# A change to a kernel

A Trainium2 kernel in Tile for eight cores. Each change is traced through the code before it is run; then its result is given, and at the end why.

## The inputs

From the reference program:

~~~python
kernel_name = 'mk_sandwich_d1_jaxref_r4_e464f4'
def setup_float32(seed: int=0):
    np.random.seed(seed)
    _w = jnp.asarray
    def _L0_attn_setup():
        import jax, jax.numpy as jnp
        import numpy as np
        EPS = 1e-06
        N_HEADS = 16
        def _stable_softmax(x):
            x_max = jax.lax.stop_gradient(jnp.max(x, axis=-1, keepdims=True))
            exp_x = jnp.exp(jnp.clip(x - x_max, -50.0, 50.0))
            return exp_x / (jnp.sum(exp_x, axis=-1, keepdims=True) + EPS)
        key = jax.random.key(0)
        k1, k2, k3 = jax.random.split(key, 3)
        B, S, D = (2, 512, 256)
        x = jax.random.normal(k1, (B, S, D), dtype=jnp.float32)
        Wqkv = jax.random.normal(k2, (3 * D, D), dtype=jnp.float32) * 0.02
        Wout = jax.random.normal(k3, (D, D), dtype=jnp.float32) * (0.02 / np.sqrt(2))
        return {'x': x, 'Wqkv': Wqkv, 'Wout': Wout}
    _L0_attn_in = _L0_attn_setup()
    def _L0_ffn_setup():
        import jax, jax.numpy as jnp
        import numpy as np
        D_IN, D_HID = (256, 1024)
        def _ternary(key, shape):
            return jax.random.randint(key, shape, -1, 2).astype(jnp.float32)
        def _tlin(x, w, s):
            return jnp.einsum('bsi,oi->bso', x, w) * s
        key = jax.random.key(0)
        ks = jax.random.split(key, 12)
        inv = lambda fan: 1.0 / np.sqrt(fan).astype(np.float32)
        return {'x': jax.random.normal(ks[0], (4, 512, D_IN), dtype=jnp.float32), 'w1_w': _ternary(ks[1], (D_HID, D_IN)), 'w1_s': jax.random.uniform(ks[2], (D_HID,), dtype=jnp.float32) * inv(D_IN), 'w2_w': _ternary(ks[3], (D_HID, D_IN)), 'w2_s': jax.random.uniform(ks[4], (D_HID,), dtype=jnp.float32) * inv(D_IN), 'h1_w': _ternary(ks[5], (D_HID, D_HID)), 'h1_s': jax.random.uniform(ks[6], (D_HID,), dtype=jnp.float32) * inv(D_HID), 'h2_w': _ternary(ks[7], (D_HID, D_HID)), 'h2_s': jax.random.uniform(ks[8], (D_HID,), dtype=jnp.float32) * inv(D_HID), 'w3_w': _ternary(ks[9], (D_IN, D_HID)), 'w3_s': jax.random.uniform(ks[10], (D_IN,), dtype=jnp.float32) * inv(D_HID)}
    _L0_ffn_in = _L0_ffn_setup()
    _d = {'L0_attn_x': _L0_attn_in['x'], 'L0_attn_Wqkv': _L0_attn_in['Wqkv'], 'L0_attn_Wout': _L0_attn_in['Wout'], 'L0_ffn_w1_w': _L0_ffn_in['w1_w'], 'L0_ffn_w1_s': _L0_ffn_in['w1_s'], 'L0_ffn_w2_w': _L0_ffn_in['w2_w'], 'L0_ffn_w2_s': _L0_ffn_in['w2_s'], 'L0_ffn_h1_w': _L0_ffn_in['h1_w'], 'L0_ffn_h1_s': _L0_ffn_in['h1_s'], 'L0_ffn_h2_w': _L0_ffn_in['h2_w'], 'L0_ffn_h2_s': _L0_ffn_in['h2_s'], 'L0_ffn_w3_w': _L0_ffn_in['w3_w'], 'L0_ffn_w3_s': _L0_ffn_in['w3_s']}
    _x0 = _d['L0_attn_x']
    _d['L0_attn_x'] = jax.random.normal(jax.random.fold_in(jax.random.key(0), 1), (4, 1024, 256), dtype=_x0.dtype)
    del _x0
    return _d
def setup_inputs():
    return {k: jnp.asarray(v).astype(jnp.bfloat16) for k, v in setup_float32(0).items()}
~~~

## The kernel

This version passes the check below.

~~~python
import concourse.bass as bass
import concourse.tile as tile
from concourse import mybir
BF = mybir.dt.bfloat16
F32 = mybir.dt.float32
ALU = mybir.AluOpType
ACT = mybir.ActivationFunctionType
PSUM = bass.MemoryType.PSUM
def input_shard_spec():
    return {"L0_attn_x": (("core_a", "core_b"), None, None)}
def kernel(tc, ins, outs):
    nc = tc.nc
    x = ins["L0_attn_x"]
    out = outs[0]
    import contextlib
    with contextlib.ExitStack() as es:
        cp = es.enter_context(tc.tile_pool(name="const", bufs=1))
        wk = es.enter_context(tc.tile_pool(name="work", bufs=2))
        pp = es.enter_context(tc.tile_pool(name="pt", bufs=4))
        ps_s = es.enter_context(tc.tile_pool(name="ps_s", bufs=2, space=PSUM))
        ps_av = es.enter_context(tc.tile_pool(name="ps_av", bufs=1, space=PSUM))
        ps_m = es.enter_context(tc.tile_pool(name="ps_m", bufs=3, space=PSUM))
        body(tc, nc, ins, out, x, cp, wk, pp, ps_s, ps_av, ps_m)
def body(tc, nc, ins, out, x, cp, wk, pp, ps_s, ps_av, ps_m):
    pid = nc.sync.partition_id()
    half = pid % 2
    xs = cp.tile([128, 8, 256], BF, name="xs")
    xf = x[0, :, :]
    own = nc.sync.snap(half * 512)
    oth = nc.sync.snap(512 - half * 512)
    nc.sync.dma_start(out=xs[:, 0:4, :], in_=xf[bass.ds(own, 512), :].rearrange("(t p) d -> p t d", p=128))
    nc.sync.dma_start(out=xs[:, 4:8, :], in_=xf[bass.ds(oth, 512), :].rearrange("(t p) d -> p t d", p=128))
    def wT(name, rows, cols):
        t = cp.tile([128, cols // 128, rows], BF, name=name + "T")
        nc.sync.dma_start_transpose(out=t[:], in_=ins[name][:, :])
        return t
    wqkvT = wT("L0_attn_Wqkv", 768, 256)
    woT = wT("L0_attn_Wout", 256, 256)
    w1T = wT("L0_ffn_w1_w", 1024, 256)
    w2T = wT("L0_ffn_w2_w", 1024, 256)
    h1T = wT("L0_ffn_h1_w", 1024, 1024)
    h2T = wT("L0_ffn_h2_w", 1024, 1024)
    w3T = wT("L0_ffn_w3_w", 256, 1024)
    srow = cp.tile([32, 128], BF, name="srow")
    for i, n in enumerate(["w1_s", "w2_s", "h1_s", "h2_s"]):
        nc.scalar.dma_start(out=srow[i * 8:(i + 1) * 8, :], in_=ins["L0_ffn_" + n][:].rearrange("(m p) -> m p", p=128))
    w3s = cp.tile([128, 256], BF, name="w3s")
    nc.scalar.dma_start(out=w3s[:], in_=ins["L0_ffn_w3_s"][:].unsqueeze(0).to_broadcast([128, 256]))
    ident = cp.tile([128, 128], BF, name="ident")
    nc.gpsimd.memset(ident[:], 1.0)
    nc.gpsimd.affine_select(out=ident[:], in_=ident[:], compare_op=ALU.is_equal, fill=0.0, base=0, pattern=[[-1, 128]], channel_multiplier=1)
    msk = cp.tile([128, 2, 4], F32, name="msk")
    nc.gpsimd.memset(msk[:], 1.0)
    nc.gpsimd.affine_select(out=msk[:], in_=msk[:], compare_op=ALU.is_ge, fill=0.0, base=0, pattern=[[-64, 2], [-16, 4]], channel_multiplier=1)
    nc.gpsimd.affine_select(out=msk[:], in_=msk[:], compare_op=ALU.is_ge, fill=0.0, base=15, pattern=[[64, 2], [16, 4]], channel_multiplier=-1)
    m4 = cp.tile([128, 4], F32, name="m4")
    nc.gpsimd.tensor_tensor(out=m4[:], in0=msk[:, 0, :], in1=msk[:, 1, :], op=ALU.add)
    mhalf = cp.tile([128, 8], F32, name="mhalf")
    nc.gpsimd.memset(mhalf[:], -0.5)
    def rstd_of(mv, n, tag):
        ve = wk.tile([128, n], F32, name="ve" + tag)
        nc.gpsimd.tensor_scalar(out=ve[:], in0=mv[:, :, 1], scalar1=1e-5, scalar2=None, op0=ALU.add)
        r = wk.tile([128, n], F32, name="r" + tag)
        nc.gpsimd.tensor_tensor(out=r[:], in0=ve[:], in1=mhalf[:, 0:n], op=ALU.pow)
        return r
    mv1 = cp.tile([128, 8, 2], F32, name="mv1")
    for t in range(8):
        st = wk.tile([128, 6], F32, name="st")
        nc.vector.bn_stats(out=st[:], in_=xs[:, t, :])
        nc.vector.bn_aggr(out=mv1[:, t, :], in_=st[:])
    xT = cp.tile([128, 2, 1024], BF, name="xT")
    for hf in range(2):
        r1 = rstd_of(mv1[:, hf * 4:(hf + 1) * 4, :], 4, "1")
        pT = ps_m.tile([128, 2, 512], BF, name="pm")
        for i in range(4):
            t = hf * 4 + i
            xn = wk.tile([128, 256], BF, name="xn")
            nc.vector.tensor_scalar(out=xn[:], in0=xs[:, t, :], scalar1=mv1[:, t, 0:1], scalar2=r1[:, i:i + 1], op0=ALU.subtract, op1=ALU.mult)
            for d in range(2):
                nc.tensor.transpose(out=pT[:, d, i * 128:(i + 1) * 128], in_=xn[:, d * 128:(d + 1) * 128], identity=ident[:])
        nc.vector.tensor_copy(out=xT[:, :, hf * 512:(hf + 1) * 512], in_=pT[:])
    pS = ps_m.tile([128, 32], BF, name="pm")
    nc.tensor.transpose(out=pS[:], in_=srow[:], identity=ident[0:32, 0:32])
    sc = cp.tile([128, 4, 8], F32, name="sc")
    nc.vector.tensor_copy(out=sc[:].rearrange("p a b -> p (a b)"), in_=pS[:])
    sc1h = cp.tile([128, 8], F32, name="sc1h")
    nc.gpsimd.tensor_scalar(out=sc1h[:], in0=sc[:, 0, :], scalar1=0.5, scalar2=None, op0=ALU.mult)
    s12 = cp.tile([128, 8], F32, name="s12")
    nc.gpsimd.tensor_tensor(out=s12[:], in0=sc1h[:], in1=sc[:, 1, :], op=ALU.mult)
    KT = [cp.tile([128, 1024], BF, name=f"KT{g}") for g in range(2)]
    Qm = [cp.tile([128, 4, 4, 128], BF, name=f"Qm{g}") for g in range(2)]
    V = cp.tile([128, 8, 16, 17], BF, name="V")
    nc.gpsimd.memset(V[:, :, :, 16:17], 1.0)
    for g in range(2):
        pq = ps_m.tile([128, 512], F32, name="pm")
        for d in range(2):
            nc.tensor.matmul(pq[:], lhsT=wqkvT[:, d, g * 128:(g + 1) * 128], rhs=xT[:, d, 0:512], start=d == 0, stop=d == 1)
        qt = wk.tile([128, 512], BF, name="qt")
        nc.vector.tensor_copy(out=qt[:], in_=pq[:])
        for j in range(4):
            nc.vector.tensor_scalar(out=Qm[g][:, :, j, :], in0=qt[:].rearrange("p (b q) -> p b q", q=128), scalar1=m4[:, j:j + 1], scalar2=None, op0=ALU.mult)
        for hf in range(2):
            pk = ps_m.tile([128, 512], F32, name="pm")
            for d in range(2):
                nc.tensor.matmul(pk[:], lhsT=wqkvT[:, d, 256 + g * 128:256 + (g + 1) * 128], rhs=xT[:, d, hf * 512:(hf + 1) * 512], start=d == 0, stop=d == 1)
            nc.vector.tensor_copy(out=KT[g][:, hf * 512:(hf + 1) * 512], in_=pk[:])
    for t in range(8):
        pv = ps_m.tile([128, 256], F32, name="pm")
        for d in range(2):
            nc.tensor.matmul(pv[:], lhsT=xT[:, d, t * 128:(t + 1) * 128], rhs=wqkvT[:, d, 512:768], start=d == 0, stop=d == 1)
        nc.vector.tensor_copy(out=V[:, t, :, 0:16], in_=pv[:].rearrange("p (h d) -> p h d", d=16))
    fin = cp.tile([128, 4, 256], BF, name="fin")
    def attention(b):
        av = ps_av.tile([128, 16, 17], F32, name="av")
        for kt in range(8):
            for g in range(2):
                s = ps_s.tile([128, 8, 128], F32, name="s")
                for r in range(2):
                    nc.tensor.matmul(s[:, r * 4:(r + 1) * 4, :], lhsT=KT[g][r * 64:(r + 1) * 64, kt * 128:(kt + 1) * 128],
                                     rhs=Qm[g][r * 64:(r + 1) * 64, b, :, :], start=True, stop=True)
                P = pp.tile([128, 8, 128], BF, name="P")
                nc.scalar.activation(out=P[:], in_=s[:], func=ACT.Exp, scale=0.25)
                for h in range(8):
                    H = g * 8 + h
                    nc.tensor.matmul(av[:, H, :], lhsT=P[:, h, :], rhs=V[:, kt, H, :], start=(kt == 0 and g == 0 and h == 0),
                                     stop=(kt == 7 and g == 1 and h == 7), skip_group_check=True)
        return av
    def post(b, av):
        den = wk.tile([128, 16], F32, name="den")
        nc.vector.tensor_scalar(out=den[:], in0=av[:, :, 16], scalar1=1e-6, scalar2=None, op0=ALU.add)
        rden = wk.tile([128, 16], F32, name="rden")
        nc.vector.reciprocal(out=rden[:], in_=den[:])
        o = wk.tile([128, 16, 16], BF, name="o")
        nc.vector.tensor_tensor(out=o[:], in0=av[:, :, 0:16], in1=rden[:].unsqueeze(2).to_broadcast([128, 16, 16]), op=ALU.mult)
        pT = ps_m.tile([128, 2, 128], BF, name="pm")
        of = o[:].rearrange("p h d -> p (h d)")
        for d in range(2):
            nc.tensor.transpose(out=pT[:, d, :], in_=of[:, d * 128:(d + 1) * 128], identity=ident[:])
        oT = wk.tile([128, 2, 128], BF, name="oT")
        nc.vector.tensor_copy(out=oT[:], in_=pT[:])
        pa = ps_m.tile([128, 256], F32, name="pm")
        for d in range(2):
            nc.tensor.matmul(pa[:], lhsT=oT[:, d, :], rhs=woT[:, d, :], start=d == 0, stop=d == 1)
        st = wk.tile([128, 6], F32, name="st2")
        mv = wk.tile([128, 1, 2], F32, name="mv2")
        nc.vector.bn_stats(out=st[:], in_=pa[:])
        nc.vector.bn_aggr(out=mv[:, 0, :], in_=st[:])
        r = rstd_of(mv, 1, "2")
        t = wk.tile([128, 256], F32, name="t2")
        nc.vector.tensor_scalar(out=t[:], in0=pa[:], scalar1=mv[:, 0, 0:1], scalar2=r[:, 0:1], op0=ALU.subtract, op1=ALU.mult)
        x1 = wk.tile([128, 256], F32, name="x1")
        nc.vector.tensor_tensor(out=x1[:], in0=t[:], in1=xs[:, b, :], op=ALU.add)
        st = wk.tile([128, 6], F32, name="st3")
        mv = wk.tile([128, 1, 2], F32, name="mv3")
        nc.vector.bn_stats(out=st[:], in_=x1[:])
        nc.vector.bn_aggr(out=mv[:, 0, :], in_=st[:])
        r = rstd_of(mv, 1, "3")
        xn = wk.tile([128, 256], BF, name="xn3")
        nc.vector.tensor_scalar(out=xn[:], in0=x1[:], scalar1=mv[:, 0, 0:1], scalar2=r[:, 0:1], op0=ALU.subtract, op1=ALU.mult)
        pT = ps_m.tile([128, 2, 128], BF, name="pm")
        for d in range(2):
            nc.tensor.transpose(out=pT[:, d, :], in_=xn[:, d * 128:(d + 1) * 128], identity=ident[:])
        x1T = wk.tile([128, 2, 128], BF, name="x1T")
        nc.vector.tensor_copy(out=x1T[:], in_=pT[:])
        return x1, x1T
    def ffn(b, x1, x1T):
        hT = wk.tile([128, 8, 128], BF, name="hT")
        for mh in range(4):
            p1 = ps_m.tile([128, 2, 2, 128], F32, name="pm")
            for w, W in enumerate((w1T, w2T)):
                for mi in range(2):
                    m = mh * 2 + mi
                    for d in range(2):
                        nc.tensor.matmul(p1[:, w, mi, :], lhsT=W[:, d, m * 128:(m + 1) * 128], rhs=x1T[:, d, :], start=d == 0, stop=d == 1)
            t = wk.tile([128, 2, 128], F32, name="tanh")
            for mi in range(2):
                m = mh * 2 + mi
                nc.scalar.activation(out=t[:, mi, :], in_=p1[:, 0, mi, :], func=ACT.Tanh, scale=sc1h[:, m:m + 1])
            u = wk.tile([128, 2, 128], F32, name="u")
            nc.vector.scalar_tensor_tensor(out=u[:], in0=t[:], scalar=1.0, in1=p1[:, 0, :, :], op0=ALU.add, op1=ALU.mult)
            for mi in range(2):
                m = mh * 2 + mi
                nc.vector.scalar_tensor_tensor(out=hT[:, m, :], in0=p1[:, 1, mi, :], scalar=s12[:, m:m + 1], in1=u[:, mi, :], op0=ALU.mult, op1=ALU.mult)
        cur = hT
        for li, W in enumerate((h1T, h2T)):
            nxt = wk.tile([128, 8, 128], BF, name=f"g{li}")
            for mh in range(2):
                p = ps_m.tile([128, 4, 128], F32, name="pm")
                for mi in range(4):
                    m = mh * 4 + mi
                    for k in range(8):
                        nc.tensor.matmul(p[:, mi, :], lhsT=W[:, k, m * 128:(m + 1) * 128], rhs=cur[:, k, :], start=k == 0, stop=k == 7)
                for mi in range(4):
                    m = mh * 4 + mi
                    nc.scalar.activation(out=nxt[:, m, :], in_=p[:, mi, :], func=ACT.Gelu, scale=sc[:, 2 + li, m:m + 1])
            cur = nxt
        py = ps_m.tile([128, 256], F32, name="pm")
        for k in range(8):
            nc.tensor.matmul(py[:], lhsT=cur[:, k, :], rhs=w3T[:, k, :], start=k == 0, stop=k == 7)
        y = wk.tile([128, 256], F32, name="y")
        nc.vector.tensor_tensor(out=y[:], in0=py[:], in1=w3s[:], op=ALU.mult)
        st = wk.tile([128, 6], F32, name="st4")
        mv = wk.tile([128, 1, 2], F32, name="mv4")
        nc.vector.bn_stats(out=st[:], in_=y[:])
        nc.vector.bn_aggr(out=mv[:, 0, :], in_=st[:])
        r = rstd_of(mv, 1, "4")
        t = wk.tile([128, 256], F32, name="t4")
        nc.vector.tensor_scalar(out=t[:], in0=y[:], scalar1=mv[:, 0, 0:1], scalar2=r[:, 0:1], op0=ALU.subtract, op1=ALU.mult)
        nc.vector.tensor_tensor(out=fin[:, b, :], in0=t[:], in1=x1[:], op=ALU.add)
    for b in range(4):
        av = attention(b)
        x1, x1T = post(b, av)
        ffn(b, x1, x1T)
    every = cp.tile([128, 8, 1024], BF, name="every")
    with tc.collective(replica_groups=[list(range(8))], shared_outs=[every[:]], sems=1) as cc:
        (recv,) = cc.sems
        inc = cc.remote_dma_broadcast_einops(every[:], fin[:].rearrange("p b d -> p (b d)"), remote_sem=recv, repeat="R p f -> S p R f")
        cc.wait_inc(recv, inc, acquire=[every[:]])
    o4 = out[:, :, :].flatten_outer_dims().rearrange("(r b p) d -> p r b d", p=128, b=4)
    for r in range(8):
        eng = nc.sync if r % 2 == 0 else nc.scalar
        eng.dma_start(out=o4[:, r, :, :], in_=every[:, r, :].rearrange("p (b d) -> p b d", d=256))
~~~

## The check

Each version is built for the chip and then run in the instruction-level simulator with its race detector on. The run must end, and the outputs must be finite and agree with the reference within bounds. A version can fail by a data race, a semaphore race, a deadlock, NaN or inf, wrong values, a read of memory that it has not written, or a refusal by the build. The simulator fills memory that was never written with NaN and refuses most reads of bytes that still belong to an earlier tile. Tile gives a tile its slot at its first write; tiles of one tag take their slots in the order in which the code first writes them, while other ready work may be reordered; a deadlock over slots is found when the kernel is built. The race detector takes semaphore waits and drains, with what follows from them, as order. Queue order serves between TensorE's matmuls and transposes, except in the row-tile case below; on another engine it does not order a compute instruction's write after an earlier compute instruction's read, whatever the distance. It also counts as data races, when nothing orders them, two engines on one PSUM bank and 32-partition quadrant, reads included; two matmuls from different row tiles of one tiling mode into one bank and quadrant; and two Pool instructions in which different Q7 cores both read or both write the same 16 partitions, the cores being counted from each operand's start partition. A wait on an engine's compute instruction covers its earlier compute instructions. Most reads of SBUF or PSUM bytes last written under another tensor's name are refused, padding included.

## Change 1, to the kernel above

~~~diff
--- before.py
+++ after.py
@@ -1,3 +1,4 @@
+import contextlib
 import concourse.bass as bass
 import concourse.tile as tile
 from concourse import mybir
@@ -6,217 +7,317 @@
 ALU = mybir.AluOpType
 ACT = mybir.ActivationFunctionType
 PSUM = bass.MemoryType.PSUM
+ET = mybir.EngineType
 def input_shard_spec():
     return {"L0_attn_x": (("core_a", "core_b"), None, None)}
 def kernel(tc, ins, outs):
-    nc = tc.nc
-    x = ins["L0_attn_x"]
-    out = outs[0]
-    import contextlib
     with contextlib.ExitStack() as es:
-        cp = es.enter_context(tc.tile_pool(name="const", bufs=1))
-        wk = es.enter_context(tc.tile_pool(name="work", bufs=2))
-        pp = es.enter_context(tc.tile_pool(name="pt", bufs=4))
-        ps_s = es.enter_context(tc.tile_pool(name="ps_s", bufs=2, space=PSUM))
-        ps_av = es.enter_context(tc.tile_pool(name="ps_av", bufs=1, space=PSUM))
-        ps_m = es.enter_context(tc.tile_pool(name="ps_m", bufs=3, space=PSUM))
-        body(tc, nc, ins, out, x, cp, wk, pp, ps_s, ps_av, ps_m)
-def body(tc, nc, ins, out, x, cp, wk, pp, ps_s, ps_av, ps_m):
-    pid = nc.sync.partition_id()
-    half = pid % 2
-    xs = cp.tile([128, 8, 256], BF, name="xs")
-    xf = x[0, :, :]
-    own = nc.sync.snap(half * 512)
-    oth = nc.sync.snap(512 - half * 512)
-    nc.sync.dma_start(out=xs[:, 0:4, :], in_=xf[bass.ds(own, 512), :].rearrange("(t p) d -> p t d", p=128))
-    nc.sync.dma_start(out=xs[:, 4:8, :], in_=xf[bass.ds(oth, 512), :].rearrange("(t p) d -> p t d", p=128))
-    def wT(name, rows, cols):
-        t = cp.tile([128, cols // 128, rows], BF, name=name + "T")
-        nc.sync.dma_start_transpose(out=t[:], in_=ins[name][:, :])
-        return t
-    wqkvT = wT("L0_attn_Wqkv", 768, 256)
-    woT = wT("L0_attn_Wout", 256, 256)
-    w1T = wT("L0_ffn_w1_w", 1024, 256)
-    w2T = wT("L0_ffn_w2_w", 1024, 256)
-    h1T = wT("L0_ffn_h1_w", 1024, 1024)
-    h2T = wT("L0_ffn_h2_w", 1024, 1024)
-    w3T = wT("L0_ffn_w3_w", 256, 1024)
-    srow = cp.tile([32, 128], BF, name="srow")
-    for i, n in enumerate(["w1_s", "w2_s", "h1_s", "h2_s"]):
-        nc.scalar.dma_start(out=srow[i * 8:(i + 1) * 8, :], in_=ins["L0_ffn_" + n][:].rearrange("(m p) -> m p", p=128))
-    w3s = cp.tile([128, 256], BF, name="w3s")
-    nc.scalar.dma_start(out=w3s[:], in_=ins["L0_ffn_w3_s"][:].unsqueeze(0).to_broadcast([128, 256]))
-    ident = cp.tile([128, 128], BF, name="ident")
-    nc.gpsimd.memset(ident[:], 1.0)
-    nc.gpsimd.affine_select(out=ident[:], in_=ident[:], compare_op=ALU.is_equal, fill=0.0, base=0, pattern=[[-1, 128]], channel_multiplier=1)
-    msk = cp.tile([128, 2, 4], F32, name="msk")
-    nc.gpsimd.memset(msk[:], 1.0)
-    nc.gpsimd.affine_select(out=msk[:], in_=msk[:], compare_op=ALU.is_ge, fill=0.0, base=0, pattern=[[-64, 2], [-16, 4]], channel_multiplier=1)
-    nc.gpsimd.affine_select(out=msk[:], in_=msk[:], compare_op=ALU.is_ge, fill=0.0, base=15, pattern=[[64, 2], [16, 4]], channel_multiplier=-1)
-    m4 = cp.tile([128, 4], F32, name="m4")
-    nc.gpsimd.tensor_tensor(out=m4[:], in0=msk[:, 0, :], in1=msk[:, 1, :], op=ALU.add)
-    mhalf = cp.tile([128, 8], F32, name="mhalf")
-    nc.gpsimd.memset(mhalf[:], -0.5)
-    def rstd_of(mv, n, tag):
-        ve = wk.tile([128, n], F32, name="ve" + tag)
-        nc.gpsimd.tensor_scalar(out=ve[:], in0=mv[:, :, 1], scalar1=1e-5, scalar2=None, op0=ALU.add)
-        r = wk.tile([128, n], F32, name="r" + tag)
-        nc.gpsimd.tensor_tensor(out=r[:], in0=ve[:], in1=mhalf[:, 0:n], op=ALU.pow)
-        return r
-    mv1 = cp.tile([128, 8, 2], F32, name="mv1")
-    for t in range(8):
-        st = wk.tile([128, 6], F32, name="st")
-        nc.vector.bn_stats(out=st[:], in_=xs[:, t, :])
-        nc.vector.bn_aggr(out=mv1[:, t, :], in_=st[:])
-    xT = cp.tile([128, 2, 1024], BF, name="xT")
-    for hf in range(2):
-        r1 = rstd_of(mv1[:, hf * 4:(hf + 1) * 4, :], 4, "1")
-        pT = ps_m.tile([128, 2, 512], BF, name="pm")
-        for i in range(4):
-            t = hf * 4 + i
-            xn = wk.tile([128, 256], BF, name="xn")
-            nc.vector.tensor_scalar(out=xn[:], in0=xs[:, t, :], scalar1=mv1[:, t, 0:1], scalar2=r1[:, i:i + 1], op0=ALU.subtract, op1=ALU.mult)
+        Kernel(tc, ins, outs[0], es).run()
+class Kernel:
+    def __init__(self, tc, ins, out, es):
+        self.tc, self.nc, self.ins, self.out = tc, tc.nc, ins, out
+        pool = lambda **k: es.enter_context(tc.tile_pool(**k))
+        self.cp = pool(name="const", bufs=1)
+        self.wk = pool(name="work", bufs=2)
+        self.pp = pool(name="pt", bufs=3)
+        self.ps_s = pool(name="ps_s", bufs=1, space=PSUM)
+        self.ps_av = pool(name="ps_av", bufs=1, space=PSUM)
+        self.ps_m = pool(name="ps_m", bufs=2, space=PSUM)
+    def run(self):
+        self.loads()
+        self.consts()
+        self.project()
+        self.main()
+        self.gather()
+    def loads(self):
+        nc, cp, ins = self.nc, self.cp, self.ins
+        x = ins["L0_attn_x"][0, :, :]
+        self.xs = xs = cp.tile([128, 8, 256], BF, name="xs")
+        for eng, first in ((nc.sync, True), (nc.scalar, False)):
+            half = eng.partition_id() % 2
+            off = eng.snap(half * 512 if first else 512 - half * 512)
+            t = 0 if first else 4
+            eng.dma_start(out=xs[:, t:t + 4, :], in_=x[bass.ds(off, 512), :].rearrange("(t p) d -> p t d", p=128))
+        def wT(name, rows, cols):
+            t = cp.tile([128, cols // 128, rows], BF, name=name + "T")
+            nc.sync.dma_start_transpose(out=t[:], in_=ins[name][:, :])
+            return t
+        self.wqkvT = wT("L0_attn_Wqkv", 768, 256)
+        self.woT = wT("L0_attn_Wout", 256, 256)
+        self.raw = {}
+        for n, r, c in (("w1", 1024, 256), ("w2", 1024, 256), ("h1", 1024, 1024), ("h2", 1024, 1024), ("w3", 256, 1024)):
+            self.raw[n] = wT(f"L0_ffn_{n}_w", r, c)
+        self.sb = {}
+        for n, w in (("w1", 1024), ("w2", 1024), ("h1", 1024), ("h2", 1024), ("w3", 256)):
+            t = cp.tile([128, w], BF, name="sb_" + n)
+            nc.scalar.dma_start(out=t[:], in_=ins[f"L0_ffn_{n}_s"][:].unsqueeze(0).to_broadcast([128, w]))
+            self.sb[n] = t
+    def consts(self):
+        nc, cp = self.nc, self.cp
+        self.ident = ident = cp.tile([128, 128], BF, name="ident")
+        nc.gpsimd.memset(ident[:], 1.0)
+        nc.gpsimd.affine_select(out=ident[:], in_=ident[:], compare_op=ALU.is_equal, fill=0.0, base=0, pattern=[[-1, 128]], channel_multiplier=1)
+        msk = cp.tile([128, 4, 2], F32, name="msk")
+        nc.gpsimd.memset(msk[:], 1.0)
+        nc.gpsimd.affine_select(out=msk[:], in_=msk[:], compare_op=ALU.is_ge, fill=0.0, base=0, pattern=[[-32, 4], [-16, 2]], channel_multiplier=1)
+        nc.gpsimd.affine_select(out=msk[:], in_=msk[:], compare_op=ALU.is_ge, fill=0.0, base=15, pattern=[[32, 4], [16, 2]], channel_multiplier=-1)
+        self.m2 = m2 = cp.tile([128, 2], F32, name="m2")
+        nc.gpsimd.tensor_tensor(out=msk[:, 0:2, :], in0=msk[:, 0:2, :], in1=msk[:, 2:4, :], op=ALU.add)
+        nc.gpsimd.tensor_tensor(out=m2[:], in0=msk[:, 0, :], in1=msk[:, 1, :], op=ALU.add)
+        self.mhalf = cp.tile([128, 1], F32, name="mhalf")
+        nc.gpsimd.memset(self.mhalf[:], -0.5)
+        self.eps = cp.tile([128, 1], F32, name="eps")
+        nc.gpsimd.memset(self.eps[:], 1e-5)
+    def project(self):
+        nc, cp, wk, ps = self.nc, self.cp, self.wk, self.ps_m
+        xs, W = self.xs, self.wqkvT
+        self.KT = KT = [cp.tile([128, 1024], BF, name=f"KT{g}") for g in range(2)]
+        self.Qm = Qm = [cp.tile([128, 4, 2, 128], BF, name=f"Qm{g}") for g in range(2)]
+        self.V = V = cp.tile([128, 8, 16, 17], BF, name="V")
+        nc.gpsimd.memset(V[:, :, :, 16:17], 1.0)
+        xT = [cp.tile([128, 2, 512], BF, name=f"xT{h}") for h in range(2)]
+        self.xT = xT
+        def ln(hf):
+            mv = cp.tile([128, 4, 2], F32, name=f"mv1{hf}")
+            for i in range(4):
+                st = wk.tile([128, 6], F32, name="st")
+                nc.vector.bn_stats(out=st[:], in_=xs[:, hf * 4 + i, :])
+                nc.vector.bn_aggr(out=mv[:, i, :], in_=st[:])
+            sd = wk.tile([128, 4], F32, name="sd")
+            nc.scalar.activation(out=sd[:], in_=mv[:, :, 1], func=ACT.Sqrt, bias=self.eps[:])
+            r = wk.tile([128, 4], F32, name="r1")
+            nc.vector.reciprocal(out=r[:], in_=sd[:])
+            nb = wk.tile([128, 4], F32, name="nb")
+            nc.vector.scalar_tensor_tensor(out=nb[:], in0=mv[:, :, 0], scalar=-1.0, in1=r[:], op0=ALU.mult, op1=ALU.mult)
+            pT = ps.tile([128, 2, 512], BF, name="pm")
+            for i in range(4):
+                t = hf * 4 + i
+                xn = wk.tile([128, 256], BF, name="xn", bufs=4)
+                if i % 2 == 0:
+                    nc.vector.tensor_scalar(out=xn[:], in0=xs[:, t, :], scalar1=r[:, i:i + 1], scalar2=nb[:, i:i + 1], op0=ALU.mult, op1=ALU.add)
+                else:
+                    nc.scalar.activation(out=xn[:], in_=xs[:, t, :], func=ACT.Identity, scale=r[:, i:i + 1], bias=nb[:, i:i + 1])
+                for d in range(2):
+                    nc.tensor.transpose(out=pT[:, d, i * 128:(i + 1) * 128], in_=xn[:, d * 128:(d + 1) * 128], identity=self.ident[:])
+            if hf == 0:
+                nc.vector.tensor_copy(out=xT[hf][:, 0, :], in_=pT[:, 0, :])
+                nc.scalar.copy(out=xT[hf][:, 1, :], in_=pT[:, 1, :])
+            else:
+                nc.vector.tensor_copy(out=xT[hf][:], in_=pT[:])
+        def kproj(g, hf, eng):
+            pk = ps.tile([128, 512], F32, name="pm")
             for d in range(2):
-                nc.tensor.transpose(out=pT[:, d, i * 128:(i + 1) * 128], in_=xn[:, d * 128:(d + 1) * 128], identity=ident[:])
-        nc.vector.tensor_copy(out=xT[:, :, hf * 512:(hf + 1) * 512], in_=pT[:])
-    pS = ps_m.tile([128, 32], BF, name="pm")
-    nc.tensor.transpose(out=pS[:], in_=srow[:], identity=ident[0:32, 0:32])
-    sc = cp.tile([128, 4, 8], F32, name="sc")
-    nc.vector.tensor_copy(out=sc[:].rearrange("p a b -> p (a b)"), in_=pS[:])
-    sc1h = cp.tile([128, 8], F32, name="sc1h")
-    nc.gpsimd.tensor_scalar(out=sc1h[:], in0=sc[:, 0, :], scalar1=0.5, scalar2=None, op0=ALU.mult)
-    s12 = cp.tile([128, 8], F32, name="s12")
-    nc.gpsimd.tensor_tensor(out=s12[:], in0=sc1h[:], in1=sc[:, 1, :], op=ALU.mult)
-    KT = [cp.tile([128, 1024], BF, name=f"KT{g}") for g in range(2)]
-    Qm = [cp.tile([128, 4, 4, 128], BF, name=f"Qm{g}") for g in range(2)]
-    V = cp.tile([128, 8, 16, 17], BF, name="V")
-    nc.gpsimd.memset(V[:, :, :, 16:17], 1.0)
-    for g in range(2):
-        pq = ps_m.tile([128, 512], F32, name="pm")
-        for d in range(2):
-            nc.tensor.matmul(pq[:], lhsT=wqkvT[:, d, g * 128:(g + 1) * 128], rhs=xT[:, d, 0:512], start=d == 0, stop=d == 1)
-        qt = wk.tile([128, 512], BF, name="qt")
-        nc.vector.tensor_copy(out=qt[:], in_=pq[:])
-        for j in range(4):
-            nc.vector.tensor_scalar(out=Qm[g][:, :, j, :], in0=qt[:].rearrange("p (b q) -> p b q", q=128), scalar1=m4[:, j:j + 1], scalar2=None, op0=ALU.mult)
-        for hf in range(2):
-            pk = ps_m.tile([128, 512], F32, name="pm")
+                nc.tensor.matmul(pk[:], lhsT=W[:, d, 256 + g * 128:256 + (g + 1) * 128], rhs=xT[hf][:, d, :], start=d == 0, stop=d == 1)
+            o = KT[g][:, hf * 512:(hf + 1) * 512]
+            if eng is nc.scalar:
+                nc.scalar.copy(out=o, in_=pk[:])
+            else:
+                nc.vector.tensor_copy(out=o, in_=pk[:])
+        def qproj(g):
+            pq = ps.tile([128, 4, 128], F32, name="pm")
             for d in range(2):
-                nc.tensor.matmul(pk[:], lhsT=wqkvT[:, d, 256 + g * 128:256 + (g + 1) * 128], rhs=xT[:, d, hf * 512:(hf + 1) * 512], start=d == 0, stop=d == 1)
-            nc.vector.tensor_copy(out=KT[g][:, hf * 512:(hf + 1) * 512], in_=pk[:])
-    for t in range(8):
-        pv = ps_m.tile([128, 256], F32, name="pm")
-        for d in range(2):
-            nc.tensor.matmul(pv[:], lhsT=xT[:, d, t * 128:(t + 1) * 128], rhs=wqkvT[:, d, 512:768], start=d == 0, stop=d == 1)
-        nc.vector.tensor_copy(out=V[:, t, :, 0:16], in_=pv[:].rearrange("p (h d) -> p h d", d=16))
-    fin = cp.tile([128, 4, 256], BF, name="fin")
-    def attention(b):
-        av = ps_av.tile([128, 16, 17], F32, name="av")
-        for kt in range(8):
-            for g in range(2):
-                s = ps_s.tile([128, 8, 128], F32, name="s")
-                for r in range(2):
-                    nc.tensor.matmul(s[:, r * 4:(r + 1) * 4, :], lhsT=KT[g][r * 64:(r + 1) * 64, kt * 128:(kt + 1) * 128],
-                                     rhs=Qm[g][r * 64:(r + 1) * 64, b, :, :], start=True, stop=True)
-                P = pp.tile([128, 8, 128], BF, name="P")
-                nc.scalar.activation(out=P[:], in_=s[:], func=ACT.Exp, scale=0.25)
-                for h in range(8):
-                    H = g * 8 + h
-                    nc.tensor.matmul(av[:, H, :], lhsT=P[:, h, :], rhs=V[:, kt, H, :], start=(kt == 0 and g == 0 and h == 0),
-                                     stop=(kt == 7 and g == 1 and h == 7), skip_group_check=True)
-        return av
-    def post(b, av):
+                nc.tensor.matmul(pq[:], lhsT=W[:, d, g * 128:(g + 1) * 128], rhs=xT[0][:, d, :], start=d == 0, stop=d == 1)
+            for i in range(2):
+                nc.vector.tensor_scalar(out=Qm[g][:, :, i, :], in0=pq[:], scalar1=self.m2[:, i:i + 1], scalar2=None, op0=ALU.mult)
+        def vproj(t):
+            pv = ps.tile([128, 2, 16, 16], F32, name="pm")
+            for i in range(2):
+                for d in range(2):
+                    nc.tensor.matmul(pv[:, i, :, :], lhsT=xT[t // 4][:, d, (t + i) % 4 * 128:((t + i) % 4 + 1) * 128], rhs=W[:, d, 512:768], start=d == 0, stop=d == 1)
+            nc.vector.tensor_copy(out=V[:, t:t + 2, :, 0:16], in_=pv[:])
+        ln(0)
+        for g in range(2):
+            kproj(g, 0, nc.scalar)
+            qproj(g)
+        vproj(0)
+        vproj(2)
+        ln(1)
+        for g in range(2):
+            kproj(g, 1, nc.vector)
+        vproj(4)
+        vproj(6)
+        for n, rows, eng in (("w1", 1024, nc.vector), ("w2", 1024, nc.vector), ("h1", 1024, nc.gpsimd), ("h2", 1024, nc.gpsimd), ("w3", 256, nc.vector)):
+            t = self.raw[n]
+            for k in range(t.shape[1]):
+                eng.tensor_tensor(out=t[:, k, :], in0=t[:, k, :], in1=self.sb[n][:], op=ALU.mult)
+    def s_unit(self, u):
+        nc = self.nc
+        cs = self.units[u]
+        n = len(cs)
+        s = self.ps_s.tile([128, n, 512], F32, name=f"s{n}")
+        for g in range(2):
+            for i, (b, kt, j) in enumerate(cs):
+                nc.tensor.matmul(s[:, i, g * 256:(g + 1) * 256], lhsT=self.KT[g][32 * j:32 * j + 32, kt * 128:(kt + 1) * 128],
+                                 rhs=self.Qm[g][32 * j:32 * j + 32, b, :, :], start=True, stop=True)
+        return s
+    def exp_unit(self, u, s):
+        n = len(self.units[u])
+        P = self.pp.tile([128, n, 2, 2, 128], BF, name=f"P{n}")
+        self.nc.scalar.activation(out=P[:].rearrange("p a b c d -> p (a b c d)"), in_=s[:].rearrange("p a b -> p (a b)"), func=ACT.Exp, scale=0.25)
+        return P
+    def av_combo(self, P, i, b, kt, j):
+        nc = self.nc
+        if kt == 0 and j == 0:
+            self.av = self.ps_av.tile([128, 16, 17], F32, name="av")
+        for g in range(2):
+            for h in range(2):
+                H = g * 8 + 2 * j + h
+                nc.tensor.matmul(self.av[:, H, :], lhsT=P[:, i, g, h, :], rhs=self.V[:, kt, H, :], start=(kt == 0 and j == 0 and g == 0 and h == 0),
+                                 stop=(kt == 7 and j == 3 and g == 1 and h == 1), skip_group_check=True)
+    def ln_stats(self, src, tag):
+        nc, wk = self.nc, self.wk
+        st = wk.tile([128, 6], F32, name="st" + tag)
+        mv = wk.tile([128, 2], F32, name="mv" + tag)
+        nc.vector.bn_stats(out=st[:], in_=src)
+        nc.vector.bn_aggr(out=mv[:], in_=st[:])
+        ve = wk.tile([128, 1], F32, name="ve" + tag)
+        nc.vector.tensor_scalar(out=ve[:], in0=mv[:, 1:2], scalar1=1e-5, scalar2=None, op0=ALU.add)
+        r = wk.tile([128, 1], F32, name="r" + tag)
+        nc.gpsimd.tensor_tensor(out=r[:], in0=ve[:], in1=self.mhalf[:], op=ALU.pow)
+        return mv[:, 0:1], r[:]
+    def post(self, b, av):
+        nc, wk, ps = self.nc, self.wk, self.ps_m
         den = wk.tile([128, 16], F32, name="den")
         nc.vector.tensor_scalar(out=den[:], in0=av[:, :, 16], scalar1=1e-6, scalar2=None, op0=ALU.add)
         rden = wk.tile([128, 16], F32, name="rden")
         nc.vector.reciprocal(out=rden[:], in_=den[:])
         o = wk.tile([128, 16, 16], BF, name="o")
         nc.vector.tensor_tensor(out=o[:], in0=av[:, :, 0:16], in1=rden[:].unsqueeze(2).to_broadcast([128, 16, 16]), op=ALU.mult)
-        pT = ps_m.tile([128, 2, 128], BF, name="pm")
+        yield
+        pT = ps.tile([128, 2, 128], BF, name="pm")
         of = o[:].rearrange("p h d -> p (h d)")
         for d in range(2):
-            nc.tensor.transpose(out=pT[:, d, :], in_=of[:, d * 128:(d + 1) * 128], identity=ident[:])
+            nc.tensor.transpose(out=pT[:, d, :], in_=of[:, d * 128:(d + 1) * 128], identity=self.ident[:])
         oT = wk.tile([128, 2, 128], BF, name="oT")
         nc.vector.tensor_copy(out=oT[:], in_=pT[:])
-        pa = ps_m.tile([128, 256], F32, name="pm")
+        yield
+        pa = ps.tile([128, 256], F32, name="pm")
         for d in range(2):
-            nc.tensor.matmul(pa[:], lhsT=oT[:, d, :], rhs=woT[:, d, :], start=d == 0, stop=d == 1)
-        st = wk.tile([128, 6], F32, name="st2")
-        mv = wk.tile([128, 1, 2], F32, name="mv2")
-        nc.vector.bn_stats(out=st[:], in_=pa[:])
-        nc.vector.bn_aggr(out=mv[:, 0, :], in_=st[:])
-        r = rstd_of(mv, 1, "2")
+            nc.tensor.matmul(pa[:], lhsT=oT[:, d, :], rhs=self.woT[:, d, :], start=d == 0, stop=d == 1)
+        mu, r = self.ln_stats(pa[:], "2")
         t = wk.tile([128, 256], F32, name="t2")
-        nc.vector.tensor_scalar(out=t[:], in0=pa[:], scalar1=mv[:, 0, 0:1], scalar2=r[:, 0:1], op0=ALU.subtract, op1=ALU.mult)
-        x1 = wk.tile([128, 256], F32, name="x1")
-        nc.vector.tensor_tensor(out=x1[:], in0=t[:], in1=xs[:, b, :], op=ALU.add)
-        st = wk.tile([128, 6], F32, name="st3")
-        mv = wk.tile([128, 1, 2], F32, name="mv3")
-        nc.vector.bn_stats(out=st[:], in_=x1[:])
-        nc.vector.bn_aggr(out=mv[:, 0, :], in_=st[:])
-        r = rstd_of(mv, 1, "3")
+        nc.vector.tensor_scalar(out=t[:], in0=pa[:], scalar1=mu, scalar2=r, op0=ALU.subtract, op1=ALU.mult)
+        x1 = wk.tile([128, 256], F32, name="x1", bufs=3)
+        nc.vector.tensor_tensor(out=x1[:], in0=t[:], in1=self.xs[:, b, :], op=ALU.add)
+        mu, r = self.ln_stats(x1[:], "3")
         xn = wk.tile([128, 256], BF, name="xn3")
-        nc.vector.tensor_scalar(out=xn[:], in0=x1[:], scalar1=mv[:, 0, 0:1], scalar2=r[:, 0:1], op0=ALU.subtract, op1=ALU.mult)
-        pT = ps_m.tile([128, 2, 128], BF, name="pm")
+        nc.vector.tensor_scalar(out=xn[:], in0=x1[:], scalar1=mu, scalar2=r, op0=ALU.subtract, op1=ALU.mult)
+        yield
+        yield
+        pT = ps.tile([128, 2, 128], BF, name="pm")
         for d in range(2):
-            nc.tensor.transpose(out=pT[:, d, :], in_=xn[:, d * 128:(d + 1) * 128], identity=ident[:])
-        x1T = wk.tile([128, 2, 128], BF, name="x1T")
+            nc.tensor.transpose(out=pT[:, d, :], in_=xn[:, d * 128:(d + 1) * 128], identity=self.ident[:])
+        x1T = wk.tile([128, 2, 128], BF, name="x1T", bufs=3)
         nc.vector.tensor_copy(out=x1T[:], in_=pT[:])
-        return x1, x1T
-    def ffn(b, x1, x1T):
+        self.ready.append((b, x1, x1T))
+    def ffn(self, b, x1, x1T):
+        nc, wk, ps = self.nc, self.wk, self.ps_m
+        R = self.raw
         hT = wk.tile([128, 8, 128], BF, name="hT")
-        for mh in range(4):
-            p1 = ps_m.tile([128, 2, 2, 128], F32, name="pm")
-            for w, W in enumerate((w1T, w2T)):
-                for mi in range(2):
-                    m = mh * 2 + mi
-                    for d in range(2):
-                        nc.tensor.matmul(p1[:, w, mi, :], lhsT=W[:, d, m * 128:(m + 1) * 128], rhs=x1T[:, d, :], start=d == 0, stop=d == 1)
+        def act1(p1, q):
             t = wk.tile([128, 2, 128], F32, name="tanh")
-            for mi in range(2):
-                m = mh * 2 + mi
-                nc.scalar.activation(out=t[:, mi, :], in_=p1[:, 0, mi, :], func=ACT.Tanh, scale=sc1h[:, m:m + 1])
+            nc.scalar.activation(out=t[:], in_=p1[:, 0, :, :], func=ACT.Tanh, scale=0.5)
             u = wk.tile([128, 2, 128], F32, name="u")
             nc.vector.scalar_tensor_tensor(out=u[:], in0=t[:], scalar=1.0, in1=p1[:, 0, :, :], op0=ALU.add, op1=ALU.mult)
-            for mi in range(2):
-                m = mh * 2 + mi
-                nc.vector.scalar_tensor_tensor(out=hT[:, m, :], in0=p1[:, 1, mi, :], scalar=s12[:, m:m + 1], in1=u[:, mi, :], op0=ALU.mult, op1=ALU.mult)
+            nc.vector.scalar_tensor_tensor(out=hT[:, 2 * q:2 * q + 2, :], in0=u[:], scalar=0.5, in1=p1[:, 1, :, :], op0=ALU.mult, op1=ALU.mult)
+        prev = None
+        for q in range(4):
+            p1 = ps.tile([128, 2, 2, 128], F32, name="pm")
+            for w, Wt in enumerate((R["w1"], R["w2"])):
+                for mi in range(2):
+                    m = q * 2 + mi
+                    for d in range(2):
+                        nc.tensor.matmul(p1[:, w, mi, :], lhsT=Wt[:, d, m * 128:(m + 1) * 128], rhs=x1T[:, d, :], start=d == 0, stop=d == 1)
+            if prev is not None:
+                act1(*prev)
+            prev = (p1, q)
+            yield 530
+        act1(*prev)
+        yield 300
         cur = hT
-        for li, W in enumerate((h1T, h2T)):
+        for li, Wt in enumerate((R["h1"], R["h2"])):
             nxt = wk.tile([128, 8, 128], BF, name=f"g{li}")
+            banks = []
             for mh in range(2):
-                p = ps_m.tile([128, 4, 128], F32, name="pm")
+                p = ps.tile([128, 4, 128], F32, name="pm")
+                banks.append(p)
                 for mi in range(4):
                     m = mh * 4 + mi
                     for k in range(8):
-                        nc.tensor.matmul(p[:, mi, :], lhsT=W[:, k, m * 128:(m + 1) * 128], rhs=cur[:, k, :], start=k == 0, stop=k == 7)
-                for mi in range(4):
-                    m = mh * 4 + mi
-                    nc.scalar.activation(out=nxt[:, m, :], in_=p[:, mi, :], func=ACT.Gelu, scale=sc[:, 2 + li, m:m + 1])
+                        nc.tensor.matmul(p[:, mi, :], lhsT=Wt[:, k, m * 128:(m + 1) * 128], rhs=cur[:, k, :], start=k == 0, stop=k == 7)
+                    yield 530
+            yield 10000
+            for mh in range(2):
+                nc.scalar.activation(out=nxt[:, mh * 4:(mh + 1) * 4, :], in_=banks[mh][:], func=ACT.Gelu)
+            yield 10000
             cur = nxt
-        py = ps_m.tile([128, 256], F32, name="pm")
+        py = ps.tile([128, 256], F32, name="pm")
         for k in range(8):
-            nc.tensor.matmul(py[:], lhsT=cur[:, k, :], rhs=w3T[:, k, :], start=k == 0, stop=k == 7)
-        y = wk.tile([128, 256], F32, name="y")
-        nc.vector.tensor_tensor(out=y[:], in0=py[:], in1=w3s[:], op=ALU.mult)
-        st = wk.tile([128, 6], F32, name="st4")
-        mv = wk.tile([128, 1, 2], F32, name="mv4")
-        nc.vector.bn_stats(out=st[:], in_=y[:])
-        nc.vector.bn_aggr(out=mv[:, 0, :], in_=st[:])
-        r = rstd_of(mv, 1, "4")
+            nc.tensor.matmul(py[:], lhsT=cur[:, k, :], rhs=R["w3"][:, k, :], start=k == 0, stop=k == 7)
+        mu, r = self.ln_stats(py[:], "4")
         t = wk.tile([128, 256], F32, name="t4")
-        nc.vector.tensor_scalar(out=t[:], in0=y[:], scalar1=mv[:, 0, 0:1], scalar2=r[:, 0:1], op0=ALU.subtract, op1=ALU.mult)
-        nc.vector.tensor_tensor(out=fin[:, b, :], in0=t[:], in1=x1[:], op=ALU.add)
-    for b in range(4):
-        av = attention(b)
-        x1, x1T = post(b, av)
-        ffn(b, x1, x1T)
-    every = cp.tile([128, 8, 1024], BF, name="every")
-    with tc.collective(replica_groups=[list(range(8))], shared_outs=[every[:]], sems=1) as cc:
-        (recv,) = cc.sems
-        inc = cc.remote_dma_broadcast_einops(every[:], fin[:].rearrange("p b d -> p (b d)"), remote_sem=recv, repeat="R p f -> S p R f")
-        cc.wait_inc(recv, inc, acquire=[every[:]])
-    o4 = out[:, :, :].flatten_outer_dims().rearrange("(r b p) d -> p r b d", p=128, b=4)
-    for r in range(8):
-        eng = nc.sync if r % 2 == 0 else nc.scalar
-        eng.dma_start(out=o4[:, r, :, :], in_=every[:, r, :].rearrange("p (b d) -> p b d", d=256))
+        nc.vector.tensor_scalar(out=t[:], in0=py[:], scalar1=mu, scalar2=r, op0=ALU.subtract, op1=ALU.mult)
+        nc.vector.tensor_tensor(out=self.fin[:, b, :], in0=t[:], in1=x1[:], op=ALU.add)
+        yield 1060
+    def main(self):
+        tc = self.tc
+        self.fin = self.cp.tile([128, 4, 256], BF, name="fin")
+        combos = [(b, kt, j) for b in range(4) for kt in range(8) for j in range(4)]
+        self.units, i = [], 0
+        while i < len(combos):
+            n = 3 if len(self.units) % 2 == 0 else 2
+            self.units.append(combos[i:i + n])
+            i += n
+        self.ready, posts, worker = [], [], None
+        pend = []
+        QUOTA = 1060
+        def work(quota):
+            nonlocal worker
+            used = 0
+            while used < quota:
+                if worker is None:
+                    if not self.ready:
+                        return
+                    worker = self.ffn(*self.ready.pop(0))
+                c = next(worker, None)
+                if c is None:
+                    worker = None
+                else:
+                    used += c
+        with tc.manual_schedule(engines={ET.PE, ET.Activation}):
+            n = len(self.units)
+            s = {0: self.s_unit(0)}
+            for u in range(n):
+                if u + 1 < n:
+                    s[u + 1] = self.s_unit(u + 1)
+                P = self.exp_unit(u, s.pop(u))
+                posts = [p for p in posts if next(p, 0) != 0]
+                todo, pend = pend, [(P, i, *c) for i, c in enumerate(self.units[u])]
+                for k, item in enumerate(todo):
+                    self.av_combo(*item)
+                    if item[3] == 7 and item[4] == 3:
+                        posts.append(self.post(item[2], self.av))
+                        next(posts[-1])
+                        pend = todo[k + 1:] + pend
+                        break
+                work(QUOTA)
+            while pend or posts or self.ready or worker:
+                for item in pend:
+                    self.av_combo(*item)
+                    if item[3] == 7 and item[4] == 3:
+                        posts.append(self.post(item[2], self.av))
+                pend = []
+                posts = [p for p in posts if next(p, 0) != 0]
+                work(QUOTA)
+    def gather(self):
+        tc, nc = self.tc, self.nc
+        fin = self.fin
+        every = self.cp.tile([128, 8, 1024], BF, name="every")
+        with tc.collective(replica_groups=[list(range(8))], shared_outs=[every[:]], sems=1) as cc:
+            (recv,) = cc.sems
+            inc = cc.remote_dma_broadcast_einops(every[:], fin[:].rearrange("p b d -> p (b d)"), remote_sem=recv, repeat="R p f -> S p R f")
+            cc.wait_inc(recv, inc, acquire=[every[:]])
+        o4 = self.out[:, :, :].flatten_outer_dims().rearrange("(r b p) d -> p r b d", p=128, b=4)
+        for r in range(8):
+            eng = nc.sync if r % 2 == 0 else nc.scalar
+            eng.dma_start(out=o4[:, r, :, :], in_=every[:, r, :].rearrange("p (b d) -> p b d", d=256))
~~~

### Trace

1. Hunks in order.
- Pools: `pt` bufs 4 to 3, `ps_s` 2 to 1, `ps_m` 3 to 2.
- `loads`: the second half of `xs` moves to the ACT queue; `srow` and `w3s` give way to five broadcast tiles `sb_*`.
- `consts`: `m4` becomes `m2`; `eps` is added.
- `project`: two `xT` tiles, LN by ACT Sqrt plus reciprocal, paired `vproj`, and weights scaled in place.
- `s_unit`, `exp_unit`, `av_combo`: units of three or two combos, K=32 row tiles, tags `s3`, `s2`, `P3`, `P2`.
- `post`, `ffn`: generators over `pm`.
- `main`: PE and Activation in manual order.
- `gather`: same statements.

2. PSUM space. `s3` is [128,3,512] F32, 3 banks; `s2` is 2; `av` is 16·17·4 = 1088 bytes, 1 bank; `pm` is at most 2048 bytes, 2 slots. The total is 3+2+1+2 = 8, exactly PSUM. SBUF tiles total roughly 141 KiB, far from the limit.

3. Are units only of size 3 or 2? There are 4·8·4 = 128 combos. Fifty units take 25·5 = 125; unit 50 is even and takes 125..127, three combos. No `s1` tag appears.

4. Head layout. `msk[p,a,i]` is 1 for 32a+16i <= p <= 32a+16i+15. The first add folds a=2,3 onto 0,1, the second folds those, so `m2[p,i]` is 1 where (p%32)//16 == i. Rows 32j..32j+31 of block g hold heads 2j and 2j+1, which is `H = g * 8 + 2 * j + h`. Masking zeroes the other head, so K=32 gives the per-head product. Score columns are g·256 + h·128 + q, and `P[:, i, g, h, :]` reads the same offset.

5. Do different row tiles write one bank? The Trainium skill's PSUM page names that as a collision. In `s[:, i, g * 256:(g + 1) * 256]` each i is 512 F32, a whole bank. Unit 0 holds (0,0,0),(0,0,1),(0,0,2): row tiles 0, 32, 64 in banks 0, 1, 2. The g=1 pass returns to bank i with the same j. Unit 1 puts j=3 and then j=0 of kt=1 in separate banks of `s2`. Unit 2 reuses `s3` with j=1,2,3, so row tiles change per bank, but with bufs=1 its first write waits for exp(0), which waited for unit 0's matmuls. Unit 50 reuses it after exp(48). Closed by the `i` index and the slot wait. `start=True` at g=1 clears bits only; the g=0 half is already complete.

6. `av` flags: the first matmul for each b is kt=0, j=0, g=0, h=0, which alone clears the bank. The other heads find clear bits and overwrite; later kt accumulate. This needs combo order. When the b=0 end is met inside `todo`, `pend = todo[k + 1:] + pend` puts leftovers before the next unit, keeping ascending order. (0,7,3) is combo 31: units 0..11 cover 0..29 and unit 12 holds 30,31,32; combo 32 is deferred. It makes the new `av`, after `next(posts[-1])` has emitted both reads of the old one. DVE's two reads have only earlier dependences, so the single slot frees.

7. Do `P` slots suffice? `P3` for unit u needs unit u-6's slot, whose av matmuls were emitted by iteration u-4 even with deferral. `P2` is alike. Closed.

8. Does `ps_m` with two slots lock up? In the ffn first stage p1(q-1) stays unread while p1(q) is written; p1(q-2) has its `act1` already emitted. An intervening post tile is freed by DVE work that needs only PE, DVE and Pool results. The quota gives iterations A: q0,q1; B: q2,q3; C: act1(3), then both `h1` banks (300+530+530); D: `yield 10000`; E: Gelus; F: `h2` banks; G; H: Gelus; I: `py`. Both slots are held from C until E's Gelus. If a post transposes in D, PE waits there for a Gelu. ACT's queue before that Gelu holds exp(D) and exp(E). exp(E) needs s(E), emitted at the top of iteration D, ahead of `posts = [...]`. Its slots depend on exp(E-2) and old av matmuls. The Gelu itself needs matmuls from C. So no cycle exists even then. A post step in E queues behind D's and waits for the same Gelus.

9. How does the overlap fall? A boundary at T makes the x1T ready at T+4, and `py` lands at T+12; the next boundary comes after 12 or 13 units, and its first step takes no `pm` tile. Any overlap with the tail has `py` read by DVE and Pool-dependent work, again acyclic. In the draining loop no exp remains and Gelus still depend only on earlier matmuls. It terminates: `next(p, 0)` drops finished posts, since `None != 0` keeps live ones, and `worker` becomes None.

10. LN split. `pT` [128,2,512] BF is 2048 bytes, one bank; for hf=0 DVE reads half and ACT the other. Can these reads collide? They share bank and quadrants, and the skill counts reads against reads. Tile's bank tracking serializes any same-bank pair of two engines within a tensor, so the `scalar.copy` waits for the `tensor_copy`. In `act1`, DVE's read of p1 waits for `t` from the tanh, so that pair is ordered too.

11. LN arithmetic: r = 1/sqrt(var+1e-5), `nb` = -mean·r, and x·r+nb equals (x-mean)·r. DVE and ACT both take [128,1] scalars. `eps` is written by Pool before use.

12. `vproj`: t=0 gives slices 0,1 of `xT[0]`; t=2 gives 2,3; t=4 and 6 use `xT[1]` at 0,1 and 2,3. Each i group finishes before the next start clears bits in the shared 2048-byte bank. The copy into `V[:, t:t + 2, :, 0:16]` leaves the ones column from Pool.

13. Matmul outputs and rhs now differ in how free dims are grouped: [128,256] against [32,2,128], [128,16,16] against 256, [128,4,128] against 512. Counts agree (256, 256, 512) and all stay in one bank. Whether the builder also compares the grouping is not printed; the Trainium skill does not say. It remains as a small risk.

14. Scaled weights: transposed tiles have output channels on the free dim, matching `sb_*` widths 1024 or 256. Ternary times a bf16 scale is exact. The gate is 0.5·(tanh(a/2)+1)·a·c, as before. `w3s` is no longer needed since `w3` carries it. Each DVE op has at most one PSUM tensor, Pool has none, and SBUF inputs start at partition 0.

15. Loads: transposes all stay on the SP queue, so one transposing stream. The ACT offset is snapped on ACT itself, rows 512 - half·512, inside 1024. `fin` is written for b=0..3 before the broadcast reads it.

16. Weighing: nothing traced fails. The riskiest new access is the K=32 row tiles into shared `s` banks, closed by one j per bank index i plus the exp between reuses; next is the two-slot `pm` with delayed Gelus, closed by s(E) preceding the post step. The forecast is a pass, with residual doubt over builder checks on operand grouping.

Verdict before the run: it passes the check (chance of passing: 82 in 100).

### Result

The version deadlocked.

~~~text
concourse.bass_interp.DeadlockException: Deadlock detected!
Tile pm_1063 (needed by I-1064, InstMatmult from kernel.py::196) is waiting for a slot of tag 'pm' (without tag= or offset=, a tile's tag is its name) of pool 'ps_m' (bufs=2); all of that tag's slots are held by pm_1039, pm_958.
If the tiles on a line above must be live at the same time, raise bufs= for their tag or give some of them another tag.
Core 0, ins I-1065, InstMatmult from kernel.py::196 deadlocked waiting for instruction I-1064, InstMatmult from kernel.py::196 to start in instruction I-1065
Core 0, ins I-1068, InstBNStats from kernel.py::171 deadlocked waiting for instruction I-1065, InstMatmult from kernel.py::196 to complete in instruction I-1068
Core 0, ins I-1069, InstBNStatsAggregate from kernel.py::172 deadlocked waiting for instruction I-1068, InstBNStats from kernel.py::171 to complete in instruction I-1069
Core 0, ins I-1071, InstTensorScalarPtr from kernel.py::174 deadlocked waiting for instruction I-1069, InstBNStatsAggregate from kernel.py::172 to complete in instruction I-1071
Core 0, ins I-1073, InstTensorTensor from kernel.py::176 deadlocked waiting for instruction I-1071, InstTensorScalarPtr from kernel.py::174 to complete in instruction I-1073
Core 0, ins I-1075, InstTensorScalarPtr from kernel.py::199 deadlocked waiting for instruction I-1069, InstBNStatsAggregate from kernel.py::172 to complete in instruction I-1075
Core 0, ins I-1075, InstTensorScalarPtr from kernel.py::199 deadlocked waiting for instruction I-1073, InstTensorTensor from kernel.py::176 to complete in instruction I-1075
Core 0, ins I-1075, InstTensorScalarPtr from kernel.py::199 deadlocked waiting for instruction I-1068, InstBNStats from kernel.py::171 to start in instruction I-1075
Core 0, ins I-1077, InstTensorTensor from kernel.py::201 deadlocked waiting for instruction I-1075, InstTensorScalarPtr from kernel.py::199 to complete in instruction I-1077
Core 0, ins I-1080, InstBNStats from concourse/ker
~~~

## Trying a fix

pm_1063 is `pa` of `post(1)`: line 196 is its matmul, with the statistics of 171 behind it. `yield 530` stands inside `for mi in range(4)`, so a layer pauses eight times, not twice as step 8 counts. `ffn(0)` starts in iteration 17 and opens its `h2` banks in 25 and 27. Counting tiles and instructions back gives these as pm_958 and pm_1039. The boundary falls in 26, so `pa` comes in 28, before bank two's last sixteen matmuls. Manual PE order puts those behind `pa`; the Gelu that frees pm_1039 needs them, and pm_958's Gelu is traced in 30, behind exps whose scores also follow `pa`. The repair tried here keeps post tiles out of this span. PSUM is full, so the yield moves to each bank.

~~~diff
--- before.py
+++ after.py
@@ -246,5 +246,5 @@
                     for k in range(8):
                         nc.tensor.matmul(p[:, mi, :], lhsT=Wt[:, k, m * 128:(m + 1) * 128], rhs=cur[:, k, :], start=k == 0, stop=k == 7)
-                    yield 530
+                yield 530
             yield 10000
             for mh in range(2):
~~~

Both banks of a layer are now filled in one `work` call. With a boundary in iteration T, the feed-forward runs from T+4 to T+12; the next boundary is T+13 and its first `pm` tile T+14. That holds for boundaries 13, 26, 39 and the drain, so no post tile meets an unread bank. Slot counts and PSUM space stay the same. What remains is a fault that the deadlock hid, such as a race in the row-tiled scores. Chance of passing: 85 in 100.

The patched version passed the check.

The run confirms that whole-bank pauses remove the deadlock; the patched version was not run on a chip. The patch cures the fault for the check and gives up the finer interleaving inside a layer. `post` and `ffn` still share two slots, and that no post tile meets an unread bank rests on the iteration counts. The cause's "exps whose scores also follow `pa`" is too wide: the scores of exp(29) precede `pa`, those of exp(30) follow it. The forecast's T+13 and T+14 do not hold up to the drain: after the boundary at 39 the next one falls in the first pass of the draining loop, which is T+12, and its first `pm` tile in the second pass, T+13, still after `py` and its readers.

## Why change 1 failed

**Rule.** From the message: a tile waits until a held slot is freed. From `tc.manual_schedule` over PE and Activation: what is queued behind a waiting instruction waits too. A request for a slot is safe only if what frees one is not queued, directly or through another engine, behind that request.

**Before the change.** The original kernel finished `post` before `ffn` began, emitted each tile's readers before more than three `ps_m` tiles were open, and had no manual order.

On a chip. The build stops while the instructions are being ordered, so no program exists and nothing reaches a chip.

The trace in hindsight. Step 8 went wrong: "C: act1(3), then both `h1` banks (300+530+530)". Its argument assumed that both banks' matmuls had been emitted before any post step. In the failing version `yield 530` is indented beside `for k in range(8)`, so a layer's matmuls cost 4240, spread over four iterations or more.

Step 9 inherited the count. With the boundary at 13, `py` would come at iteration 31, T+18 and not T+12, past the next boundary at 26. Its claim that any overlap with the tail is acyclic was never tested against a half-emitted bank. Listing by hand the `pm` tiles open in iterations 25 to 28 would have shown it.

Step 16 relied on s(E) preceding the post step, which does not hold for exp(30) here. Step 2's bank sum was right. The patched version makes the code match the timeline that steps 8 and 9 had assumed.

To carry over. When generators interleave two chains that share a PSUM tag on manually ordered engines, read which loop each `yield` sits in and list the tiles held at every yield. If the other chain may then request the tag, check that at least one held slot can be freed by instructions none of which is queued, directly or through another engine, behind that request.
